# A change to a kernel

A Trainium2 kernel in Tile for eight cores. Each change is traced through the code before it is run; then its result is given, and at the end why.

## The inputs

From the reference program:

~~~python
kernel_name = 'mk_macaron_d1_jaxref_r8_17dc33'
~~~

The reference program's inputs, by name, type and shape, before any split over the cores:

~~~text
L0_attn_x: bfloat16 [8, 512, 128]
L0_attn_W_attn: bfloat16 [384, 128]
L0_attn_W_proj: bfloat16 [128, 128]
L0_attn_lora_attn_A: bfloat16 [128, 64]
L0_attn_lora_attn_B: bfloat16 [64, 384]
L0_attn_lora_proj_A: bfloat16 [128, 64]
L0_attn_lora_proj_B: bfloat16 [64, 128]
L0_attn_bn_gamma: bfloat16 [384]
L0_attn_bn_beta: bfloat16 [384]
L0_ffn_gate_w: bfloat16 [32, 128]
L0_ffn_gate_up_w: bfloat16 [32, 128, 128]
L0_ffn_down_w: bfloat16 [32, 128, 64]
~~~

## The kernel

This version passes the check below.

~~~python
import concourse.bass as bass
import concourse.tile as tile
from concourse import mybir
from concourse.masks import make_identity
F32 = mybir.dt.float32
BF16 = mybir.dt.bfloat16
ALU = mybir.AluOpType
ACT = mybir.ActivationFunctionType
AX = mybir.AxisListType
PSUM = bass.MemoryType.PSUM
EPS = 1e-5
NEG = -1.0e30
def input_shard_spec():
    return {"L0_attn_x": (("core_a", "core_b", "hbm"), None, None)}
def kernel(tc, ins, outs):
    nc = tc.nc
    P = 128
    NT = 4
    x_in = ins["L0_attn_x"]
    out = outs[0]
    groups = [list(range(8))]
    from contextlib import ExitStack
    with ExitStack() as st:
        cst = st.enter_context(tc.sbuf_pool(name="cst", bufs=1))
        wk = st.enter_context(tc.sbuf_pool(name="wk", bufs=1))
        rot = st.enter_context(tc.sbuf_pool(name="rot", bufs=4))
        pg = st.enter_context(tc.tile_pool(name="pg", bufs=2, space=PSUM))
        pu = st.enter_context(tc.tile_pool(name="pu", bufs=2, space=PSUM))
        py = st.enter_context(tc.tile_pool(name="py", bufs=1, space=PSUM))
        pm = st.enter_context(tc.tile_pool(name="pm", bufs=3, space=PSUM))
        x_sb = cst.tile([P, NT, 128], BF16, name="x_sb")
        nc.sync.dma_start(out=x_sb[:], in_=x_in[0].rearrange("(i p) c -> p i c", p=P))
        gate_sb = cst.tile([32, 128], BF16, name="gate_sb")
        nc.scalar.dma_start(out=gate_sb[:], in_=ins["L0_ffn_gate_w"][:, :])
        wgu = cst.tile([P, 2, 16, 128], BF16, name="wgu")
        gu_d = ins["L0_ffn_gate_up_w"]
        for jh in range(2):
            for g in range(2):
                src = gu_d[:, g * 64:(g + 1) * 64, :].rearrange(
                    "e (k j) h -> e k j h", k=4)[:, :, jh * 8:(jh + 1) * 8, :]
                eng = nc.sync if g == 0 else nc.scalar
                eng.dma_start(out=wgu[:, g, jh * 8:(jh + 1) * 8, :], in_=src)
        dwn = cst.tile([P, 32, 64], BF16, name="dwn")
        nc.sync.dma_start(out=dwn[:], in_=ins["L0_ffn_down_w"].rearrange("e h d -> h e d"))
        wat = cst.tile([P, 3, 128], BF16, name="wat")
        nc.scalar.dma_start(out=wat[:], in_=ins["L0_attn_W_attn"].rearrange("(i j) c -> i j c", j=3))
        la = cst.tile([P, 64], BF16, name="la")
        nc.sync.dma_start(out=la[:], in_=ins["L0_attn_lora_attn_A"][:, :])
        lb = cst.tile([64, 384], BF16, name="lb")
        nc.scalar.dma_start(out=lb[:], in_=ins["L0_attn_lora_attn_B"][:, :])
        wpr = cst.tile([P, 128], BF16, name="wpr")
        nc.sync.dma_start(out=wpr[:], in_=ins["L0_attn_W_proj"][:, :])
        pa = cst.tile([P, 64], BF16, name="pa")
        nc.scalar.dma_start(out=pa[:], in_=ins["L0_attn_lora_proj_A"][:, :])
        pb = cst.tile([64, 128], BF16, name="pb")
        nc.sync.dma_start(out=pb[:], in_=ins["L0_attn_lora_proj_B"][:, :])
        gam = cst.tile([P, 3], BF16, name="gam")
        bet = cst.tile([P, 3], BF16, name="bet")
        with nc.allow_non_contiguous_dma("gamma/beta"):
            nc.scalar.dma_start(out=gam[:], in_=ins["L0_attn_bn_gamma"].rearrange("(g p) -> p g", p=P))
            nc.sync.dma_start(out=bet[:], in_=ins["L0_attn_bn_beta"].rearrange("(g p) -> p g", p=P))
        ident = cst.tile([P, 128], BF16, name="ident")
        make_identity(nc, ident[:])
        identf = cst.tile([P, 128], F32, name="identf")
        nc.gpsimd.tensor_copy(identf[:], ident[:])
        mask = cst.tile([P, 128], BF16, name="mask")
        nc.gpsimd.memset(mask[:], 0.0)
        nc.gpsimd.affine_select(out=mask[:], in_=mask[:], pattern=[[-1, 128]],
                                compare_op=ALU.is_ge, fill=NEG, base=0, channel_multiplier=1)
        mhalf = cst.tile([P, NT], F32, name="mhalf")
        nc.gpsimd.memset(mhalf[:], -0.5)
        gateT = cst.tile([P, 32], BF16, name="gateT")
        ps = pm.tile([P, 32], BF16, tag="m")
        nc.tensor.transpose(ps[:], gate_sb[:], ident[:32, :32])
        nc.vector.tensor_copy(gateT[:], ps[:])
        wT = cst.tile([P, 2, 16, 128], BF16, name="wT")
        dT = cst.tile([P, 16, 128], BF16, name="dT")
        k = 0
        for jh in range(2):
            for g in range(2):
                ps = pm.tile([P, 8, 128], BF16, tag="m")
                for j in range(8):
                    nc.tensor.transpose(ps[:, j, :], wgu[:, g, jh * 8 + j, :], ident[:])
                if g == 0:
                    nc.scalar.copy(wT[:, g, jh * 8:(jh + 1) * 8, :], ps[:])
                else:
                    nc.vector.tensor_copy(wT[:, g, jh * 8:(jh + 1) * 8, :], ps[:])
        dwv = dwn[:].rearrange("h e (k j) -> h j (e k)", k=4)
        for jh in range(2):
            ps = pm.tile([P, 8, 128], BF16, tag="m")
            for j in range(8):
                nc.tensor.transpose(ps[:, j, :], dwv[:, jh * 8 + j, :], ident[:])
            nc.any.tensor_copy(dT[:, jh * 8:(jh + 1) * 8, :], ps[:])
        laT = cst.tile([64, 128], BF16, name="laT")
        ps = pm.tile([64, 128], BF16, tag="m")
        nc.tensor.transpose(ps[:], la[:], ident[:])
        nc.vector.tensor_copy(laT[:], ps[:])
        ps = pm.tile([P, 384], F32, tag="m")
        nc.tensor.matmul(ps[:], laT[:], lb[:], start=True, stop=True)
        wm = cst.tile([P, 3, 128], BF16, name="wm")
        nc.vector.tensor_tensor(wm[:].rearrange("p j c -> p (j c)"), ps[:],
                                wat[:].rearrange("p j c -> p (j c)"), op=ALU.add)
        wmT = cst.tile([P, 128, 3], BF16, name="wmT")
        ps = pm.tile([P, 3, 128], BF16, tag="m")
        for j in range(3):
            nc.tensor.transpose(ps[:, j, :], wm[:, j, :], ident[:])
        nc.vector.tensor_copy(wmT[:].rearrange("p i j -> p j i"), ps[:])
        wmTf = wmT[:].rearrange("p i j -> p (i j)")
        paT = cst.tile([64, 128], BF16, name="paT")
        ps = pm.tile([64, 128], BF16, tag="m")
        nc.tensor.transpose(ps[:], pa[:], ident[:])
        nc.vector.tensor_copy(paT[:], ps[:])
        ps = pm.tile([P, 128], F32, tag="m")
        nc.tensor.matmul(ps[:], wpr[:], ident[:], start=True, stop=False)
        nc.tensor.matmul(ps[:], pb[:], paT[:], start=False, stop=True)
        wmpT = cst.tile([P, 128], BF16, name="wmpT")
        nc.vector.tensor_copy(wmpT[:], ps[:])
        ps = pm.tile([P, 128], F32, tag="m")
        nc.tensor.matmul(ps[:], wpr[:], wmpT[:], start=True, stop=True)
        wcT = cst.tile([P, 128], BF16, name="wcT")
        nc.vector.tensor_copy(wcT[:], ps[:])
        def layernorm_T(src, nm):
            st6 = wk.tile([P, NT, 6], F32, name="st6" + nm)
            mv = wk.tile([P, NT, 2], F32, name="mv" + nm)
            ve = wk.tile([P, NT], F32, name="ve" + nm)
            rs = wk.tile([P, NT], F32, name="rs" + nm)
            z = wk.tile([P, NT, 128], BF16, name="z" + nm)
            zT = wk.tile([P, NT, 128], BF16, name="zT" + nm)
            for i in range(NT):
                nc.vector.bn_stats(out=st6[:, i, :], in_=src[:, i, :])
            for i in range(NT):
                nc.vector.bn_aggr(out=mv[:, i, :], in_=st6[:, i, :])
            nc.vector.tensor_scalar_add(ve[:], mv[:, :, 1], EPS)
            nc.gpsimd.tensor_tensor(rs[:], ve[:], mhalf[:], op=ALU.pow)
            pz = pm.tile([P, NT, 128], BF16, tag="m")
            for i in range(NT):
                nc.vector.tensor_scalar(z[:, i, :], src[:, i, :], mv[:, i, 0:1], rs[:, i:i + 1],
                                        op0=ALU.subtract, op1=ALU.mult)
                nc.tensor.transpose(pz[:, i, :], z[:, i, :], ident[:])
            nc.vector.tensor_copy(zT[:], pz[:])
            return zT
        def ffn(src, nm):
            zT = layernorm_T(src, nm)
            zTf = zT[:].rearrange("p i t -> p (i t)")
            pl = pm.tile([P, NT, 32], F32, tag="m")
            for i in range(NT):
                nc.tensor.matmul(pl[:, i, :], zT[:, i, :], gateT[:], start=True, stop=True)
            lg = wk.tile([P, NT, 32], F32, name="lg" + nm)
            nc.vector.tensor_copy(lg[:], pl[:])
            m8 = wk.tile([P, NT, 8], F32, name="m8" + nm)
            rep = wk.tile([P, NT, 32], F32, name="rep" + nm)
            for i in range(NT):
                nc.vector.max(out=m8[:, i, :], in_=lg[:, i, :])
                nc.vector.match_replace(out=rep[:, i, :], in_to_replace=m8[:, i, :],
                                        in_values=lg[:, i, :], imm_value=NEG)
            ex = wk.tile([P, NT, 32], F32, name="ex" + nm)
            nc.vector.tensor_tensor(lg[:], lg[:], m8[:, :, 0:1].to_broadcast([P, NT, 32]), op=ALU.subtract)
            nc.scalar.activation(ex[:], lg[:], ACT.Exp)
            nc.vector.scalar_tensor_tensor(ex[:], rep[:], 0.1 * NEG, ex[:], op0=ALU.is_lt, op1=ALU.mult)
            sm = wk.tile([P, NT], F32, name="sm" + nm)
            nc.vector.tensor_reduce(out=sm[:], in_=ex[:], axis=AX.X, op=ALU.add)
            nc.vector.tensor_scalar_mul(sm[:], sm[:], 2.0)
            rc = wk.tile([P, NT], F32, name="rc" + nm)
            nc.vector.reciprocal(rc[:], sm[:])
            cb = wk.tile([P, NT, 32], BF16, name="cb" + nm)
            nc.vector.tensor_tensor(cb[:], ex[:], rc[:].unsqueeze(2).to_broadcast([P, NT, 32]), op=ALU.mult)
            cbx = wk.tile([P, NT, 32, 4], BF16, name="cbx" + nm)
            nc.vector.tensor_copy(cbx[:], cb[:].unsqueeze(3).to_broadcast([P, NT, 32, 4]))
            pw = pm.tile([P, NT, 128], BF16, tag="m")
            for i in range(NT):
                nc.tensor.transpose(pw[:, i, :], cbx[:, i, :, :].rearrange("p e k -> p (e k)"), ident[:])
            wbc = wk.tile([P, 512], BF16, name="wbc" + nm)
            nc.vector.tensor_copy(wbc[:], pw[:].rearrange("p i t -> p (i t)"))
            y = py.tile([P, NT, 128], F32, tag="y")
            for j in range(16):
                g = pg.tile([P, 512], F32, tag="g")
                u = pu.tile([P, 512], F32, tag="u")
                nc.tensor.matmul(g[:], wT[:, 0, j, :], zTf, start=True, stop=True)
                nc.tensor.matmul(u[:], wT[:, 1, j, :], zTf, start=True, stop=True)
                s = rot.tile([P, 512], BF16, tag="s")
                nc.scalar.activation(s[:], g[:], ACT.Silu)
                t = rot.tile([P, 512], BF16, tag="t")
                nc.vector.tensor_tensor(t[:], s[:], u[:], op=ALU.mult)
                h = rot.tile([P, 512], BF16, tag="h")
                nc.vector.tensor_tensor(h[:], t[:], wbc[:], op=ALU.mult)
                for i in range(NT):
                    nc.tensor.matmul(y[:, i, :], h[:, i * 128:(i + 1) * 128], dT[:, j, :],
                                     start=(j == 0 and i == 0), stop=(j == 15), skip_group_check=True)
            return y
        y1 = ffn(x_sb, "a")
        x1 = wk.tile([P, NT, 128], F32, name="x1")
        nc.vector.tensor_tensor(x1[:], x_sb[:], y1[:], op=ALU.add)
        zT = layernorm_T(x1, "b")
        zTf = zT[:].rearrange("p i t -> p (i t)")
        stats = wk.tile([P, 6], F32, name="stats")
        xkv = wk.tile([P, 2, 512], BF16, name="xkv")
        pq = []
        for c in range(3):
            ps = pm.tile([P, 512], F32, tag="m")
            nc.tensor.matmul(ps[:], wmTf[:, c * 128:(c + 1) * 128], zTf, start=True, stop=True)
            pq.append(ps)
            st6 = wk.tile([P, 6], F32, name=f"bst{c}")
            mv = wk.tile([P, 2], F32, name=f"bmv{c}")
            nc.vector.bn_stats(out=st6[:], in_=ps[:])
            nc.vector.bn_aggr(out=mv[:], in_=st6[:])
            nc.vector.tensor_copy(stats[:, c:c + 1], mv[:, 0:1])
            nc.vector.scalar_tensor_tensor(stats[:, 3 + c:4 + c], mv[:, 0:1], mv[:, 0:1], mv[:, 1:2],
                                           op0=ALU.mult, op1=ALU.add)
            if c > 0:
                nc.scalar.copy(xkv[:, c - 1, :], ps[:])
        xq = wk.tile([P, 512], F32, name="xq")
        nc.scalar.copy(xq[:], pq[0][:])
        pst = pm.tile([6, 128], F32, tag="m")
        nc.tensor.transpose(pst[:], stats[:], identf[:])
        mine = wk.tile([6, 128], F32, name="mine")
        nc.vector.tensor_copy(mine[:], pst[:])
        every = wk.tile([6, 8, 128], F32, name="every")
        with tc.collective(replica_groups=groups, shared_outs=[every[:]], sems=1) as cc:
            (recv,) = cc.sems
            inc = cc.remote_dma_broadcast_einops(every[:], mine[:], remote_sem=recv, repeat="R p f -> S p R f")
            cc.wait_inc(recv, inc, acquire=[every[:]])
        pst = pm.tile([P, 6], F32, tag="m")
        for r in range(8):
            nc.tensor.matmul(pst[:], every[:, r, :], identf[:6, :6], start=(r == 0), stop=(r == 7))
        gs = wk.tile([P, 6], F32, name="gs")
        nc.vector.tensor_scalar_mul(gs[:], pst[:], 0.125)
        msq = wk.tile([P, 3], F32, name="msq")
        nc.vector.tensor_tensor(msq[:], gs[:, 0:3], gs[:, 0:3], op=ALU.mult)
        var = wk.tile([P, 3], F32, name="var")
        nc.vector.tensor_tensor(var[:], gs[:, 3:6], msq[:], op=ALU.subtract)
        nc.vector.tensor_scalar(var[:], var[:], 0.0, EPS, op0=ALU.max, op1=ALU.add)
        rstd = wk.tile([P, 3], F32, name="rstd")
        nc.gpsimd.tensor_tensor(rstd[:], var[:], mhalf[:, 0:3], op=ALU.pow)
        av = wk.tile([P, 3], F32, name="av")
        nc.vector.tensor_tensor(av[:], rstd[:], gam[:], op=ALU.mult)
        bv = wk.tile([P, 3], F32, name="bv")
        nc.vector.tensor_tensor(bv[:], gs[:, 0:3], av[:], op=ALU.mult)
        nc.vector.tensor_tensor(bv[:], bet[:], bv[:], op=ALU.subtract)
        ak = wk.tile([P, 1], F32, name="ak")
        nc.vector.tensor_scalar_mul(ak[:], av[:, 1:2], float(128 ** -0.5))
        qs = wk.tile([P, 2], F32, name="qs")
        nc.vector.tensor_scalar(qs[:, 0:1], av[:, 0:1], ak[:], None, op0=ALU.mult)
        nc.vector.tensor_scalar(qs[:, 1:2], bv[:, 0:1], ak[:], None, op0=ALU.mult)
        qe = wk.tile([P, 512], BF16, name="qe")
        nc.vector.tensor_scalar(qe[:], xq[:], qs[:, 0:1], qs[:, 1:2], op0=ALU.mult, op1=ALU.add)
        wca = wk.tile([P, 128], BF16, name="wca")
        nc.vector.tensor_scalar(wca[:], wcT[:], av[:, 2:3], None, op0=ALU.mult)
        vp = wk.tile([P, NT, 130], BF16, name="vp")
        nc.gpsimd.memset(vp[:, :, 128:129], 1.0)
        ps = pm.tile([P, NT, 128], F32, tag="m")
        for i in range(NT):
            nc.tensor.matmul(ps[:, i, :], xkv[:, 1, i * 128:(i + 1) * 128], wca[:], start=True, stop=True)
        nc.vector.tensor_copy(vp[:, :, 0:128], ps[:])
        bvb = wk.tile([P, 128], BF16, name="bvb")
        nc.vector.tensor_copy(bvb[:], bv[:, 2:3].to_broadcast([P, 128]))
        ps = pm.tile([P, 128], F32, tag="m")
        nc.tensor.matmul(ps[:], bvb[:], wcT[:], start=True, stop=True)
        x1b = wk.tile([P, NT, 128], F32, name="x1b")
        nc.vector.tensor_tensor(x1b[:], x1[:], ps[:].unsqueeze(1).to_broadcast([P, NT, 128]), op=ALU.add)
        x2 = wk.tile([P, NT, 128], F32, name="x2")
        for i in range(NT):
            n = (i + 1) * 128
            ss = pg.tile([P, 512], F32, tag="g")
            nc.tensor.matmul(ss[:, :n], qe[:, i * 128:(i + 1) * 128], xkv[:, 0, :n], start=True, stop=False)
            nc.tensor.matmul(ss[:, n - 128:n], ident[:], mask[:], start=False, stop=True)
            nm = rot.tile([P, 1], F32, tag="nm")
            nc.vector.tensor_reduce(out=nm[:], in_=ss[:, :n], axis=AX.X, op=ALU.max)
            nc.vector.tensor_scalar_mul(nm[:], nm[:], -1.0)
            p = rot.tile([P, 512], BF16, tag="p")
            nc.scalar.activation(p[:, :n], ss[:, :n], ACT.Exp, bias=nm[:])
            pp = pu.tile([P, 512], BF16, tag="u")
            for b in range(i + 1):
                nc.tensor.transpose(pp[:, b * 128:(b + 1) * 128], p[:, b * 128:(b + 1) * 128], ident[:])
            pT = rot.tile([P, 512], BF16, tag="pT")
            nc.vector.tensor_copy(pT[:, :n], pp[:, :n])
            po = pm.tile([P, 130], F32, tag="m")
            for b in range(i + 1):
                nc.tensor.matmul(po[:, :129], pT[:, b * 128:(b + 1) * 128], vp[:, b, :129],
                                 start=(b == 0), stop=(b == i))
            ri = rot.tile([P, 1], F32, tag="ri")
            nc.vector.reciprocal(ri[:], po[:, 128:129])
            nc.vector.scalar_tensor_tensor(x2[:, i, :], po[:, 0:128], ri[:], x1b[:, i, :],
                                           op0=ALU.mult, op1=ALU.add)
        y2 = ffn(x2, "c")
        res = wk.tile([P, 512], BF16, name="res")
        nc.vector.tensor_tensor(res[:], x2[:].rearrange("p i c -> p (i c)"),
                                y2[:].rearrange("p i c -> p (i c)"), op=ALU.add)
        allr = wk.tile([P, 8, 512], BF16, name="allr")
        with tc.collective(replica_groups=groups, shared_outs=[allr[:]], sems=1) as cc:
            (recv,) = cc.sems
            inc = cc.remote_dma_broadcast_einops(allr[:], res[:], remote_sem=recv, repeat="R p f -> S p R f")
            cc.wait_inc(recv, inc, acquire=[allr[:]])
        nc.sync.dma_start(out=out.rearrange("r (i p) c -> p r i c", p=P),
                          in_=allr[:].rearrange("p r (i c) -> p r i c", i=NT))
~~~

## The check

Each version is built for the chip and then run in the instruction-level simulator with its race detector on. The run must end, and the outputs must be finite and agree with the reference within bounds. A version can fail by a data race, a semaphore race, a deadlock, NaN or inf, wrong values, a read of memory that it has not written, or a refusal by the build. The simulator fills memory that was never written with NaN and refuses most reads of bytes that still belong to an earlier tile. Tile gives a tile its slot at its first write; tiles of one tag take their slots in the order in which the code first writes them, while other ready work may be reordered; a deadlock over slots is found when the kernel is built. The race detector takes semaphore waits and drains, with what follows from them, as order. Queue order serves between TensorE's matmuls and transposes, except in the row-tile case below; on another engine it does not order a compute instruction's write after an earlier compute instruction's read, whatever the distance. It also counts as data races, when nothing orders them, two engines on one PSUM bank and 32-partition quadrant, reads included; two matmuls from different row tiles of one tiling mode into one bank and quadrant; and two Pool instructions in which different Q7 cores both read or both write the same 16 partitions, the cores being counted from each operand's start partition. A wait on an engine's compute instruction covers its earlier compute instructions. Most reads of SBUF or PSUM bytes last written under another tensor's name are refused, padding included.

## Change 1, to the kernel above

~~~diff
--- before.py
+++ after.py
@@ -10,12 +10,11 @@
 PSUM = bass.MemoryType.PSUM
 EPS = 1e-5
 NEG = -1.0e30
+P = 128
 def input_shard_spec():
     return {"L0_attn_x": (("core_a", "core_b", "hbm"), None, None)}
 def kernel(tc, ins, outs):
     nc = tc.nc
-    P = 128
-    NT = 4
     x_in = ins["L0_attn_x"]
     out = outs[0]
     groups = [list(range(8))]
@@ -23,13 +22,14 @@
     with ExitStack() as st:
         cst = st.enter_context(tc.sbuf_pool(name="cst", bufs=1))
         wk = st.enter_context(tc.sbuf_pool(name="wk", bufs=1))
-        rot = st.enter_context(tc.sbuf_pool(name="rot", bufs=4))
+        rot = st.enter_context(tc.sbuf_pool(name="rot", bufs=8))
         pg = st.enter_context(tc.tile_pool(name="pg", bufs=2, space=PSUM))
         pu = st.enter_context(tc.tile_pool(name="pu", bufs=2, space=PSUM))
-        py = st.enter_context(tc.tile_pool(name="py", bufs=1, space=PSUM))
-        pm = st.enter_context(tc.tile_pool(name="pm", bufs=3, space=PSUM))
-        x_sb = cst.tile([P, NT, 128], BF16, name="x_sb")
-        nc.sync.dma_start(out=x_sb[:], in_=x_in[0].rearrange("(i p) c -> p i c", p=P))
+        py = st.enter_context(tc.tile_pool(name="py", bufs=2, space=PSUM))
+        pm = st.enter_context(tc.tile_pool(name="pm", bufs=2, space=PSUM))
+        x_sb = cst.tile([P, 2, 2, 128], BF16, name="x_sb")
+        nc.sync.dma_start(out=x_sb[:].rearrange("p h i c -> p h (i c)"),
+                          in_=x_in[0].rearrange("(h p i) c -> p h (i c)", h=2, i=2))
         gate_sb = cst.tile([32, 128], BF16, name="gate_sb")
         nc.scalar.dma_start(out=gate_sb[:], in_=ins["L0_ffn_gate_w"][:, :])
         wgu = cst.tile([P, 2, 16, 128], BF16, name="wgu")
@@ -43,252 +43,360 @@
         dwn = cst.tile([P, 32, 64], BF16, name="dwn")
         nc.sync.dma_start(out=dwn[:], in_=ins["L0_ffn_down_w"].rearrange("e h d -> h e d"))
         wat = cst.tile([P, 3, 128], BF16, name="wat")
-        nc.scalar.dma_start(out=wat[:], in_=ins["L0_attn_W_attn"].rearrange("(i j) c -> i j c", j=3))
+        nc.sync.dma_start(out=wat[:], in_=ins["L0_attn_W_attn"].rearrange("(i j) c -> i j c", j=3))
         la = cst.tile([P, 64], BF16, name="la")
         nc.sync.dma_start(out=la[:], in_=ins["L0_attn_lora_attn_A"][:, :])
         lb = cst.tile([64, 384], BF16, name="lb")
-        nc.scalar.dma_start(out=lb[:], in_=ins["L0_attn_lora_attn_B"][:, :])
+        nc.sync.dma_start(out=lb[:], in_=ins["L0_attn_lora_attn_B"][:, :])
         wpr = cst.tile([P, 128], BF16, name="wpr")
         nc.sync.dma_start(out=wpr[:], in_=ins["L0_attn_W_proj"][:, :])
         pa = cst.tile([P, 64], BF16, name="pa")
-        nc.scalar.dma_start(out=pa[:], in_=ins["L0_attn_lora_proj_A"][:, :])
+        nc.sync.dma_start(out=pa[:], in_=ins["L0_attn_lora_proj_A"][:, :])
         pb = cst.tile([64, 128], BF16, name="pb")
         nc.sync.dma_start(out=pb[:], in_=ins["L0_attn_lora_proj_B"][:, :])
         gam = cst.tile([P, 3], BF16, name="gam")
         bet = cst.tile([P, 3], BF16, name="bet")
         with nc.allow_non_contiguous_dma("gamma/beta"):
-            nc.scalar.dma_start(out=gam[:], in_=ins["L0_attn_bn_gamma"].rearrange("(g p) -> p g", p=P))
+            nc.sync.dma_start(out=gam[:], in_=ins["L0_attn_bn_gamma"].rearrange("(g p) -> p g", p=P))
             nc.sync.dma_start(out=bet[:], in_=ins["L0_attn_bn_beta"].rearrange("(g p) -> p g", p=P))
         ident = cst.tile([P, 128], BF16, name="ident")
         make_identity(nc, ident[:])
+        epsb = cst.tile([P, 1], F32, name="epsb")
+        nc.gpsimd.memset(epsb[:], EPS)
+        mhalf = cst.tile([P, 4], F32, name="mhalf")
+        nc.gpsimd.memset(mhalf[:], -0.5)
         identf = cst.tile([P, 128], F32, name="identf")
         nc.gpsimd.tensor_copy(identf[:], ident[:])
-        mask = cst.tile([P, 128], BF16, name="mask")
-        nc.gpsimd.memset(mask[:], 0.0)
-        nc.gpsimd.affine_select(out=mask[:], in_=mask[:], pattern=[[-1, 128]],
-                                compare_op=ALU.is_ge, fill=NEG, base=0, channel_multiplier=1)
-        mhalf = cst.tile([P, NT], F32, name="mhalf")
-        nc.gpsimd.memset(mhalf[:], -0.5)
+        msk = cst.tile([P, 2, 2, 128], BF16, name="msk")
+        nc.gpsimd.memset(msk[:], 0.0)
+        for i in range(2):
+            for k in range(2):
+                nc.gpsimd.affine_select(out=msk[:, i, k, :], in_=msk[:, i, k, :], pattern=[[-1, 128]],
+                                        compare_op=ALU.is_ge, fill=NEG, base=(0 if k <= i else -1),
+                                        channel_multiplier=1)
+        wT = cst.tile([P, 2, 16, 128], BF16, name="wT")
+        dT = cst.tile([P, 16, 128], BF16, name="dT")
+        dwv = dwn[:].rearrange("h e (k j) -> h j (e k)", k=4)
+        def prep_w(q):
+            for g in range(2):
+                pool, tag = (pg, "g") if g == 0 else (pu, "u")
+                if q >= 2:
+                    pool, tag = pm, "m"
+                ps = pool.tile([P, 4, 128], BF16, tag=tag)
+                for j in range(4):
+                    nc.tensor.transpose(ps[:, j, :], wgu[:, g, q * 4 + j, :], ident[:])
+                if g == 0:
+                    nc.scalar.copy(wT[:, g, q * 4:(q + 1) * 4, :], ps[:])
+                else:
+                    nc.vector.tensor_copy(wT[:, g, q * 4:(q + 1) * 4, :], ps[:])
+        def prep_d(q):
+            ps = pm.tile([P, 8, 128], BF16, tag="m")
+            for j in range(8):
+                nc.tensor.transpose(ps[:, j, :], dwv[:, q * 8 + j, :], ident[:])
+            nc.scalar.copy(dT[:, q * 8:(q + 1) * 8, :], ps[:])
+        def ln_stats(src, n, nm):
+            st6 = wk.tile([P, n, 6], F32, name="st6" + nm)
+            mv = wk.tile([P, n, 2], F32, name="mv" + nm)
+            for i in range(n):
+                nc.vector.bn_stats(out=st6[:, i, :], in_=src[i])
+            for i in range(n):
+                nc.vector.bn_aggr(out=mv[:, i, :], in_=st6[:, i, :])
+            return mv
+        def ln_rstd(mv, n, nm, on_act):
+            rs = wk.tile([P, n], F32, name="rs" + nm)
+            nmr = wk.tile([P, n], F32, name="nmr" + nm)
+            if on_act:
+                lv = wk.tile([P, n], F32, name="lv" + nm)
+                nc.scalar.activation(lv[:], mv[:, :, 1], ACT.Ln, bias=epsb[:])
+                nc.scalar.activation(rs[:], lv[:], ACT.Exp, scale=-0.5)
+            else:
+                ve = wk.tile([P, n], F32, name="ve" + nm)
+                nc.vector.tensor_scalar_add(ve[:], mv[:, :, 1], EPS)
+                nc.gpsimd.tensor_tensor(rs[:], ve[:], mhalf[:, :n], op=ALU.pow)
+            nc.vector.scalar_tensor_tensor(nmr[:], mv[:, :, 0], -1.0, rs[:], op0=ALU.mult, op1=ALU.mult)
+            return rs, nmr
+        def ln_apply(src, mv, rs, nmr, o, zT, nm):
+            z = wk.tile([P, 2, 128], BF16, name="z" + nm)
+            pz = pm.tile([P, 2, 128], BF16, tag="m")
+            for i in range(2):
+                k = o + i
+                if i == 0:
+                    nc.vector.tensor_scalar(z[:, i, :], src[k], mv[:, k, 0:1], rs[:, k:k + 1],
+                                            op0=ALU.subtract, op1=ALU.mult)
+                else:
+                    nc.scalar.activation(z[:, i, :], src[k], ACT.Identity, bias=nmr[:, k:k + 1],
+                                         scale=rs[:, k:k + 1])
+                nc.tensor.transpose(pz[:, i, :], z[:, i, :], ident[:])
+            nc.vector.tensor_copy(zT, pz[:].rearrange("p i t -> p (i t)"))
         gateT = cst.tile([P, 32], BF16, name="gateT")
+        def router(zT, nm):
+            pl = pm.tile([P, 2, 32], F32, tag="m")
+            for i in range(2):
+                nc.tensor.matmul(pl[:, i, :], zT[:, i * 128:(i + 1) * 128], gateT[:], start=True, stop=True)
+            m8 = wk.tile([P, 2, 8], F32, name="m8" + nm)
+            rep = wk.tile([P, 2, 32], F32, name="rep" + nm)
+            lg = wk.tile([P, 2, 32], F32, name="lg" + nm)
+            nc.vector.tensor_copy(lg[:], pl[:])
+            for i in range(2):
+                nc.vector.max(out=m8[:, i, :], in_=lg[:, i, :])
+            for i in range(2):
+                nc.vector.match_replace(out=rep[:, i, :], in_to_replace=m8[:, i, :],
+                                        in_values=lg[:, i, :], imm_value=NEG)
+            nc.vector.tensor_tensor(lg[:], lg[:], m8[:, :, 0:1].to_broadcast([P, 2, 32]), op=ALU.subtract)
+            th = wk.tile([P, 2, 32], F32, name="th" + nm)
+            nc.scalar.activation(th[:], lg[:], ACT.Tanh, scale=0.5)
+            dn = wk.tile([P, 2, 32], F32, name="dn" + nm)
+            nc.vector.tensor_scalar(dn[:], th[:], -1.0, 1.0, op0=ALU.mult, op1=ALU.add)
+            nc.vector.reciprocal(dn[:], dn[:])
+            ex = wk.tile([P, 2, 32], F32, name="ex" + nm)
+            nc.vector.scalar_tensor_tensor(ex[:], th[:], 1.0, dn[:], op0=ALU.add, op1=ALU.mult)
+            nc.vector.scalar_tensor_tensor(ex[:], rep[:], 0.1 * NEG, ex[:], op0=ALU.is_lt, op1=ALU.mult)
+            sm = wk.tile([P, 2], F32, name="sm" + nm)
+            nc.vector.tensor_reduce(out=sm[:], in_=ex[:], axis=AX.X, op=ALU.add)
+            nc.vector.tensor_scalar_mul(sm[:], sm[:], 2.0)
+            nc.vector.reciprocal(sm[:], sm[:])
+            cb = wk.tile([P, 2, 32], BF16, name="cb" + nm)
+            nc.vector.tensor_tensor(cb[:], ex[:], sm[:].unsqueeze(2).to_broadcast([P, 2, 32]), op=ALU.mult)
+            cbx = wk.tile([P, 2, 32, 4], BF16, name="cbx" + nm)
+            nc.gpsimd.tensor_copy(cbx[:], cb[:].unsqueeze(3).to_broadcast([P, 2, 32, 4]))
+            pw = pm.tile([P, 2, 128], BF16, tag="m")
+            for i in range(2):
+                nc.tensor.transpose(pw[:, i, :], cbx[:, i, :, :].rearrange("p e k -> p (e k)"), ident[:])
+            wbc = wk.tile([P, 256], BF16, name="wbc" + nm)
+            nc.vector.tensor_copy(wbc[:], pw[:].rearrange("p i t -> p (i t)"))
+            return wbc
+        def ffn_step(jj, zT, wbc, y, started, act_u, pool_h):
+            g = pg.tile([P, 2, 256], F32, tag="g")
+            u = pu.tile([P, 2, 256], F32, tag="u")
+            for b in range(2):
+                nc.tensor.matmul(g[:, b, :], wT[:, 0, 2 * jj + b, :], zT, start=True, stop=True)
+            for b in range(2):
+                nc.tensor.matmul(u[:, b, :], wT[:, 1, 2 * jj + b, :], zT, start=True, stop=True)
+            s = rot.tile([P, 2, 256], BF16, tag="s")
+            nc.scalar.activation(s[:], g[:], ACT.Silu)
+            t = rot.tile([P, 2, 256], BF16, tag="t")
+            if act_u:
+                ub = rot.tile([P, 2, 256], BF16, tag="ub")
+                nc.scalar.copy(ub[:], u[:])
+                nc.vector.tensor_tensor(t[:], s[:], ub[:], op=ALU.mult)
+            else:
+                nc.vector.tensor_tensor(t[:], s[:], u[:], op=ALU.mult)
+            h = rot.tile([P, 2, 256], BF16, tag="h")
+            eng = nc.gpsimd if pool_h else nc.vector
+            eng.tensor_tensor(h[:], t[:], wbc[:].unsqueeze(1).to_broadcast([P, 2, 256]), op=ALU.mult)
+            for b in range(2):
+                for i in range(2):
+                    nc.tensor.matmul(y[:, i, :], h[:, b, i * 128:(i + 1) * 128], dT[:, 2 * jj + b, :],
+                                     start=(not started and jj == 0 and b == 0 and i == 0),
+                                     stop=(jj == 7 and b == 1), skip_group_check=True)
+        POOL_H = (0, 2, 4, 6)
+        ACT_U = (2, 5)
+        x_t = [x_sb[:, 0, 0, :], x_sb[:, 0, 1, :], x_sb[:, 1, 0, :], x_sb[:, 1, 1, :]]
+        mv = ln_stats(x_t, 4, "a")
+        rs, nmr = ln_rstd(mv, 4, "a", True)
         ps = pm.tile([P, 32], BF16, tag="m")
         nc.tensor.transpose(ps[:], gate_sb[:], ident[:32, :32])
         nc.vector.tensor_copy(gateT[:], ps[:])
-        wT = cst.tile([P, 2, 16, 128], BF16, name="wT")
-        dT = cst.tile([P, 16, 128], BF16, name="dT")
-        k = 0
-        for jh in range(2):
-            for g in range(2):
-                ps = pm.tile([P, 8, 128], BF16, tag="m")
-                for j in range(8):
-                    nc.tensor.transpose(ps[:, j, :], wgu[:, g, jh * 8 + j, :], ident[:])
-                if g == 0:
-                    nc.scalar.copy(wT[:, g, jh * 8:(jh + 1) * 8, :], ps[:])
+        prep_w(0)
+        zTa = [wk.tile([P, 256], BF16, name=f"zTa{h}") for h in range(2)]
+        ln_apply(x_t, mv, rs, nmr, 0, zTa[0][:], "a0")
+        ln_apply(x_t, mv, rs, nmr, 2, zTa[1][:], "a1")
+        prep_w(1)
+        ys = [py.tile([P, 2, 128], F32, tag="y", name=f"y1_{h}") for h in range(2)]
+        for h in range(2):
+            nc.tensor.matmul(ys[h][:].rearrange("p i c -> p (i c)"), ident[:],
+                             x_sb[:, h].rearrange("p i c -> p (i c)"),
+                             start=True, stop=False, skip_group_check=True)
+        wb0 = router(zTa[0], "a0")
+        wb1 = None
+        for jj in range(8):
+            ffn_step(jj, zTa[0][:], wb0, ys[0], True, jj in ACT_U, jj in POOL_H)
+            if jj in (1, 3):
+                prep_w(2 + jj // 2)
+            if jj in (0, 2):
+                prep_d(jj // 2)
+            if jj == 5:
+                wb1 = router(zTa[1], "a1")
+        wm = cst.tile([P, 3, 128], BF16, name="wm")
+        wmT = cst.tile([P, 128, 3], BF16, name="wmT")
+        wcT = cst.tile([P, 128], BF16, name="wcT")
+        wmTf = wmT[:].rearrange("p i j -> p (i j)")
+        def prep_attn():
+            laT = cst.tile([64, 128], BF16, name="laT")
+            ps = pm.tile([64, 128], BF16, tag="m")
+            nc.tensor.transpose(ps[:], la[:], ident[:])
+            nc.scalar.copy(laT[:], ps[:])
+            ps = pm.tile([P, 384], F32, tag="m")
+            nc.tensor.matmul(ps[:], ident[:], wat[:].rearrange("p j c -> p (j c)"), start=True, stop=False)
+            nc.tensor.matmul(ps[:], laT[:], lb[:], start=False, stop=True)
+            nc.scalar.copy(wm[:].rearrange("p j c -> p (j c)"), ps[:])
+            ps = pm.tile([P, 3, 128], BF16, tag="m")
+            for j in range(3):
+                nc.tensor.transpose(ps[:, j, :], wm[:, j, :], ident[:])
+            nc.scalar.copy(wmT[:].rearrange("p i j -> p j i"), ps[:])
+        def prep_proj():
+            paT = cst.tile([64, 128], BF16, name="paT")
+            ps = pm.tile([64, 128], BF16, tag="m")
+            nc.tensor.transpose(ps[:], pa[:], ident[:])
+            nc.vector.tensor_copy(paT[:], ps[:])
+            ps = pm.tile([P, 128], F32, tag="m")
+            nc.tensor.matmul(ps[:], wpr[:], ident[:], start=True, stop=False)
+            nc.tensor.matmul(ps[:], pb[:], paT[:], start=False, stop=True)
+            wmpT = cst.tile([P, 128], BF16, name="wmpT")
+            nc.vector.tensor_copy(wmpT[:], ps[:])
+            ps = pm.tile([P, 128], F32, tag="m")
+            nc.tensor.matmul(ps[:], wpr[:], wmpT[:], start=True, stop=True)
+            nc.vector.tensor_copy(wcT[:], ps[:])
+        xq = wk.tile([P, 512], F32, name="xq")
+        xkv = wk.tile([P, 2, 512], BF16, name="xkv")
+        bst = wk.tile([P, 3, 2, 6], F32, name="bst")
+        zTb = wk.tile([P, 2, 256], BF16, name="zTb")
+        def qkv(h):
+            src = [ys[h][:, 0, :], ys[h][:, 1, :]]
+            mv = ln_stats(src, 2, f"b{h}")
+            rs, nmr = ln_rstd(mv, 2, f"b{h}", False)
+            ln_apply(src, mv, rs, nmr, 0, zTb[:, h, :], f"b{h}")
+            for c in range(3):
+                if h == 0:
+                    ps = pm.tile([P, 256], F32, tag="m")
                 else:
-                    nc.vector.tensor_copy(wT[:, g, jh * 8:(jh + 1) * 8, :], ps[:])
-        dwv = dwn[:].rearrange("h e (k j) -> h j (e k)", k=4)
-        for jh in range(2):
-            ps = pm.tile([P, 8, 128], BF16, tag="m")
-            for j in range(8):
-                nc.tensor.transpose(ps[:, j, :], dwv[:, jh * 8 + j, :], ident[:])
-            nc.any.tensor_copy(dT[:, jh * 8:(jh + 1) * 8, :], ps[:])
-        laT = cst.tile([64, 128], BF16, name="laT")
-        ps = pm.tile([64, 128], BF16, tag="m")
-        nc.tensor.transpose(ps[:], la[:], ident[:])
-        nc.vector.tensor_copy(laT[:], ps[:])
-        ps = pm.tile([P, 384], F32, tag="m")
-        nc.tensor.matmul(ps[:], laT[:], lb[:], start=True, stop=True)
-        wm = cst.tile([P, 3, 128], BF16, name="wm")
-        nc.vector.tensor_tensor(wm[:].rearrange("p j c -> p (j c)"), ps[:],
-                                wat[:].rearrange("p j c -> p (j c)"), op=ALU.add)
-        wmT = cst.tile([P, 128, 3], BF16, name="wmT")
-        ps = pm.tile([P, 3, 128], BF16, tag="m")
-        for j in range(3):
-            nc.tensor.transpose(ps[:, j, :], wm[:, j, :], ident[:])
-        nc.vector.tensor_copy(wmT[:].rearrange("p i j -> p j i"), ps[:])
-        wmTf = wmT[:].rearrange("p i j -> p (i j)")
-        paT = cst.tile([64, 128], BF16, name="paT")
-        ps = pm.tile([64, 128], BF16, tag="m")
-        nc.tensor.transpose(ps[:], pa[:], ident[:])
-        nc.vector.tensor_copy(paT[:], ps[:])
-        ps = pm.tile([P, 128], F32, tag="m")
-        nc.tensor.matmul(ps[:], wpr[:], ident[:], start=True, stop=False)
-        nc.tensor.matmul(ps[:], pb[:], paT[:], start=False, stop=True)
-        wmpT = cst.tile([P, 128], BF16, name="wmpT")
-        nc.vector.tensor_copy(wmpT[:], ps[:])
-        ps = pm.tile([P, 128], F32, tag="m")
-        nc.tensor.matmul(ps[:], wpr[:], wmpT[:], start=True, stop=True)
-        wcT = cst.tile([P, 128], BF16, name="wcT")
-        nc.vector.tensor_copy(wcT[:], ps[:])
-        def layernorm_T(src, nm):
-            st6 = wk.tile([P, NT, 6], F32, name="st6" + nm)
-            mv = wk.tile([P, NT, 2], F32, name="mv" + nm)
-            ve = wk.tile([P, NT], F32, name="ve" + nm)
-            rs = wk.tile([P, NT], F32, name="rs" + nm)
-            z = wk.tile([P, NT, 128], BF16, name="z" + nm)
-            zT = wk.tile([P, NT, 128], BF16, name="zT" + nm)
-            for i in range(NT):
-                nc.vector.bn_stats(out=st6[:, i, :], in_=src[:, i, :])
-            for i in range(NT):
-                nc.vector.bn_aggr(out=mv[:, i, :], in_=st6[:, i, :])
-            nc.vector.tensor_scalar_add(ve[:], mv[:, :, 1], EPS)
-            nc.gpsimd.tensor_tensor(rs[:], ve[:], mhalf[:], op=ALU.pow)
-            pz = pm.tile([P, NT, 128], BF16, tag="m")
-            for i in range(NT):
-                nc.vector.tensor_scalar(z[:, i, :], src[:, i, :], mv[:, i, 0:1], rs[:, i:i + 1],
-                                        op0=ALU.subtract, op1=ALU.mult)
-                nc.tensor.transpose(pz[:, i, :], z[:, i, :], ident[:])
-            nc.vector.tensor_copy(zT[:], pz[:])
-            return zT
-        def ffn(src, nm):
-            zT = layernorm_T(src, nm)
-            zTf = zT[:].rearrange("p i t -> p (i t)")
-            pl = pm.tile([P, NT, 32], F32, tag="m")
-            for i in range(NT):
-                nc.tensor.matmul(pl[:, i, :], zT[:, i, :], gateT[:], start=True, stop=True)
-            lg = wk.tile([P, NT, 32], F32, name="lg" + nm)
-            nc.vector.tensor_copy(lg[:], pl[:])
-            m8 = wk.tile([P, NT, 8], F32, name="m8" + nm)
-            rep = wk.tile([P, NT, 32], F32, name="rep" + nm)
-            for i in range(NT):
-                nc.vector.max(out=m8[:, i, :], in_=lg[:, i, :])
-                nc.vector.match_replace(out=rep[:, i, :], in_to_replace=m8[:, i, :],
-                                        in_values=lg[:, i, :], imm_value=NEG)
-            ex = wk.tile([P, NT, 32], F32, name="ex" + nm)
-            nc.vector.tensor_tensor(lg[:], lg[:], m8[:, :, 0:1].to_broadcast([P, NT, 32]), op=ALU.subtract)
-            nc.scalar.activation(ex[:], lg[:], ACT.Exp)
-            nc.vector.scalar_tensor_tensor(ex[:], rep[:], 0.1 * NEG, ex[:], op0=ALU.is_lt, op1=ALU.mult)
-            sm = wk.tile([P, NT], F32, name="sm" + nm)
-            nc.vector.tensor_reduce(out=sm[:], in_=ex[:], axis=AX.X, op=ALU.add)
-            nc.vector.tensor_scalar_mul(sm[:], sm[:], 2.0)
-            rc = wk.tile([P, NT], F32, name="rc" + nm)
-            nc.vector.reciprocal(rc[:], sm[:])
-            cb = wk.tile([P, NT, 32], BF16, name="cb" + nm)
-            nc.vector.tensor_tensor(cb[:], ex[:], rc[:].unsqueeze(2).to_broadcast([P, NT, 32]), op=ALU.mult)
-            cbx = wk.tile([P, NT, 32, 4], BF16, name="cbx" + nm)
-            nc.vector.tensor_copy(cbx[:], cb[:].unsqueeze(3).to_broadcast([P, NT, 32, 4]))
-            pw = pm.tile([P, NT, 128], BF16, tag="m")
-            for i in range(NT):
-                nc.tensor.transpose(pw[:, i, :], cbx[:, i, :, :].rearrange("p e k -> p (e k)"), ident[:])
-            wbc = wk.tile([P, 512], BF16, name="wbc" + nm)
-            nc.vector.tensor_copy(wbc[:], pw[:].rearrange("p i t -> p (i t)"))
-            y = py.tile([P, NT, 128], F32, tag="y")
-            for j in range(16):
-                g = pg.tile([P, 512], F32, tag="g")
-                u = pu.tile([P, 512], F32, tag="u")
-                nc.tensor.matmul(g[:], wT[:, 0, j, :], zTf, start=True, stop=True)
-                nc.tensor.matmul(u[:], wT[:, 1, j, :], zTf, start=True, stop=True)
-                s = rot.tile([P, 512], BF16, tag="s")
-                nc.scalar.activation(s[:], g[:], ACT.Silu)
-                t = rot.tile([P, 512], BF16, tag="t")
-                nc.vector.tensor_tensor(t[:], s[:], u[:], op=ALU.mult)
-                h = rot.tile([P, 512], BF16, tag="h")
-                nc.vector.tensor_tensor(h[:], t[:], wbc[:], op=ALU.mult)
-                for i in range(NT):
-                    nc.tensor.matmul(y[:, i, :], h[:, i * 128:(i + 1) * 128], dT[:, j, :],
-                                     start=(j == 0 and i == 0), stop=(j == 15), skip_group_check=True)
-            return y
-        y1 = ffn(x_sb, "a")
-        x1 = wk.tile([P, NT, 128], F32, name="x1")
-        nc.vector.tensor_tensor(x1[:], x_sb[:], y1[:], op=ALU.add)
-        zT = layernorm_T(x1, "b")
-        zTf = zT[:].rearrange("p i t -> p (i t)")
-        stats = wk.tile([P, 6], F32, name="stats")
-        xkv = wk.tile([P, 2, 512], BF16, name="xkv")
-        pq = []
+                    pool, tag = ((pg, "g"), (pg, "g"), (pu, "u"))[c]
+                    ps = pool.tile([P, 256], F32, tag=tag)
+                nc.tensor.matmul(ps[:], wmTf[:, c * 128:(c + 1) * 128], zTb[:, h, :], start=True, stop=True)
+                nc.vector.bn_stats(out=bst[:, c, h, :], in_=ps[:])
+                if c == 0:
+                    nc.scalar.copy(xq[:, h * 256:(h + 1) * 256], ps[:])
+                else:
+                    nc.scalar.copy(xkv[:, c - 1, h * 256:(h + 1) * 256], ps[:])
+        for jj in range(8):
+            ffn_step(jj, zTa[1][:], wb1, ys[1], True, jj in ACT_U, jj in POOL_H)
+            if jj == 0:
+                prep_attn()
+            if jj == 2:
+                qkv(0)
+            if jj == 4:
+                prep_proj()
+        qkv(1)
+        stats = wk.tile([P, 9], F32, name="stats")
         for c in range(3):
-            ps = pm.tile([P, 512], F32, tag="m")
-            nc.tensor.matmul(ps[:], wmTf[:, c * 128:(c + 1) * 128], zTf, start=True, stop=True)
-            pq.append(ps)
-            st6 = wk.tile([P, 6], F32, name=f"bst{c}")
-            mv = wk.tile([P, 2], F32, name=f"bmv{c}")
-            nc.vector.bn_stats(out=st6[:], in_=ps[:])
-            nc.vector.bn_aggr(out=mv[:], in_=st6[:])
-            nc.vector.tensor_copy(stats[:, c:c + 1], mv[:, 0:1])
-            nc.vector.scalar_tensor_tensor(stats[:, 3 + c:4 + c], mv[:, 0:1], mv[:, 0:1], mv[:, 1:2],
-                                           op0=ALU.mult, op1=ALU.add)
-            if c > 0:
-                nc.scalar.copy(xkv[:, c - 1, :], ps[:])
-        xq = wk.tile([P, 512], F32, name="xq")
-        nc.scalar.copy(xq[:], pq[0][:])
-        pst = pm.tile([6, 128], F32, tag="m")
+            nc.vector.bn_aggr(out=stats[:, 2 * c:2 * c + 2], in_=bst[:, c].rearrange("p h s -> p (h s)"))
+        nc.vector.tensor_tensor(stats[:, 6:9], stats[:, 0:6:2], stats[:, 0:6:2], op=ALU.mult)
+        sel9 = cst.tile([72, 9], F32, name="sel9")
+        nc.vector.tensor_reduce(out=sel9[:], in_=identf[:72, :72].rearrange("p (r s) -> p s r", s=9),
+                                axis=AX.X, op=ALU.add)
+        sel = cst.tile([72, 6], F32, name="sel")
+        nc.vector.tensor_scalar_mul(sel[:, 0:3], sel9[:, 0:6:2], 0.125)
+        nc.vector.tensor_tensor(sel[:, 3:6], sel9[:, 1:6:2], sel9[:, 6:9], op=ALU.add)
+        nc.vector.tensor_scalar_mul(sel[:, 3:6], sel[:, 3:6], 0.125)
+        pst = pm.tile([9, 128], F32, tag="m")
         nc.tensor.transpose(pst[:], stats[:], identf[:])
-        mine = wk.tile([6, 128], F32, name="mine")
+        mine = wk.tile([9, 128], F32, name="mine")
         nc.vector.tensor_copy(mine[:], pst[:])
-        every = wk.tile([6, 8, 128], F32, name="every")
+        every = wk.tile([72, 128], F32, name="every")
         with tc.collective(replica_groups=groups, shared_outs=[every[:]], sems=1) as cc:
             (recv,) = cc.sems
-            inc = cc.remote_dma_broadcast_einops(every[:], mine[:], remote_sem=recv, repeat="R p f -> S p R f")
+            inc = cc.remote_dma_broadcast_einops(every[:], mine[:], remote_sem=recv, repeat="R p f -> S (R p) f")
             cc.wait_inc(recv, inc, acquire=[every[:]])
         pst = pm.tile([P, 6], F32, tag="m")
-        for r in range(8):
-            nc.tensor.matmul(pst[:], every[:, r, :], identf[:6, :6], start=(r == 0), stop=(r == 7))
+        nc.tensor.matmul(pst[:], every[:], sel[:], start=True, stop=True)
         gs = wk.tile([P, 6], F32, name="gs")
-        nc.vector.tensor_scalar_mul(gs[:], pst[:], 0.125)
+        nc.vector.tensor_copy(gs[:], pst[:])
         msq = wk.tile([P, 3], F32, name="msq")
         nc.vector.tensor_tensor(msq[:], gs[:, 0:3], gs[:, 0:3], op=ALU.mult)
         var = wk.tile([P, 3], F32, name="var")
         nc.vector.tensor_tensor(var[:], gs[:, 3:6], msq[:], op=ALU.subtract)
-        nc.vector.tensor_scalar(var[:], var[:], 0.0, EPS, op0=ALU.max, op1=ALU.add)
+        nc.vector.tensor_scalar_max(var[:], var[:], 0.0)
         rstd = wk.tile([P, 3], F32, name="rstd")
-        nc.gpsimd.tensor_tensor(rstd[:], var[:], mhalf[:, 0:3], op=ALU.pow)
+        nc.scalar.activation(var[:], var[:], ACT.Ln, bias=epsb[:])
+        nc.scalar.activation(rstd[:], var[:], ACT.Exp, scale=-0.5)
+        gsc = cst.tile([P, 3], F32, name="gsc")
+        nc.gpsimd.tensor_copy(gsc[:], gam[:])
+        nc.gpsimd.tensor_scalar_mul(gsc[:, 1:2], gsc[:, 1:2], float(128 ** -0.5))
+        betf = cst.tile([P, 3], F32, name="betf")
+        nc.gpsimd.tensor_copy(betf[:], bet[:])
         av = wk.tile([P, 3], F32, name="av")
-        nc.vector.tensor_tensor(av[:], rstd[:], gam[:], op=ALU.mult)
-        bv = wk.tile([P, 3], F32, name="bv")
-        nc.vector.tensor_tensor(bv[:], gs[:, 0:3], av[:], op=ALU.mult)
-        nc.vector.tensor_tensor(bv[:], bet[:], bv[:], op=ALU.subtract)
-        ak = wk.tile([P, 1], F32, name="ak")
-        nc.vector.tensor_scalar_mul(ak[:], av[:, 1:2], float(128 ** -0.5))
-        qs = wk.tile([P, 2], F32, name="qs")
-        nc.vector.tensor_scalar(qs[:, 0:1], av[:, 0:1], ak[:], None, op0=ALU.mult)
-        nc.vector.tensor_scalar(qs[:, 1:2], bv[:, 0:1], ak[:], None, op0=ALU.mult)
+        nc.vector.tensor_tensor(av[:], rstd[:], gsc[:], op=ALU.mult)
+        qa = wk.tile([P, 1], F32, name="qa")
+        nc.vector.tensor_tensor(qa[:], av[:, 0:1], av[:, 1:2], op=ALU.mult)
+        qb = wk.tile([P, 1], F32, name="qb")
+        nc.vector.tensor_tensor(qb[:], betf[:, 0:1], av[:, 1:2], op=ALU.mult)
+        qn = wk.tile([P, 1], F32, name="qn")
+        nc.vector.scalar_tensor_tensor(qn[:], gs[:, 0:1], qa[:], qb[:], op0=ALU.mult, op1=ALU.subtract)
         qe = wk.tile([P, 512], BF16, name="qe")
-        nc.vector.tensor_scalar(qe[:], xq[:], qs[:, 0:1], qs[:, 1:2], op0=ALU.mult, op1=ALU.add)
+        for h in range(2):
+            nc.vector.tensor_scalar(qe[:, h * 256:(h + 1) * 256], xq[:, h * 256:(h + 1) * 256],
+                                    qa[:], qn[:], op0=ALU.mult, op1=ALU.subtract)
         wca = wk.tile([P, 128], BF16, name="wca")
         nc.vector.tensor_scalar(wca[:], wcT[:], av[:, 2:3], None, op0=ALU.mult)
-        vp = wk.tile([P, NT, 130], BF16, name="vp")
+        vp = wk.tile([P, 4, 130], BF16, name="vp")
         nc.gpsimd.memset(vp[:, :, 128:129], 1.0)
-        ps = pm.tile([P, NT, 128], F32, tag="m")
-        for i in range(NT):
-            nc.tensor.matmul(ps[:, i, :], xkv[:, 1, i * 128:(i + 1) * 128], wca[:], start=True, stop=True)
-        nc.vector.tensor_copy(vp[:, :, 0:128], ps[:])
+        pv = pm.tile([P, 4, 128], F32, tag="m")
+        for i in range(4):
+            nc.tensor.matmul(pv[:, i, :], xkv[:, 1, i * 128:(i + 1) * 128], wca[:], start=True, stop=True)
+        for h in range(2):
+            nc.scalar.copy(vp[:, 2 * h:2 * h + 2, 0:128], pv[:, 2 * h:2 * h + 2, :])
+        x1b = wk.tile([P, 4, 128], F32, name="x1b")
+        bv = wk.tile([P, 1], F32, name="bv")
+        nc.vector.scalar_tensor_tensor(bv[:], gs[:, 2:3], av[:, 2:3], betf[:, 2:3], op0=ALU.mult, op1=ALU.subtract)
         bvb = wk.tile([P, 128], BF16, name="bvb")
-        nc.vector.tensor_copy(bvb[:], bv[:, 2:3].to_broadcast([P, 128]))
-        ps = pm.tile([P, 128], F32, tag="m")
-        nc.tensor.matmul(ps[:], bvb[:], wcT[:], start=True, stop=True)
-        x1b = wk.tile([P, NT, 128], F32, name="x1b")
-        nc.vector.tensor_tensor(x1b[:], x1[:], ps[:].unsqueeze(1).to_broadcast([P, NT, 128]), op=ALU.add)
-        x2 = wk.tile([P, NT, 128], F32, name="x2")
-        for i in range(NT):
-            n = (i + 1) * 128
+        nc.vector.tensor_scalar(bvb[:], bv[:].to_broadcast([P, 128]), -1.0, None, op0=ALU.mult)
+        for h in range(2):
+            nc.tensor.matmul(ys[h][:], bvb[:], wcT[:].unsqueeze(1).to_broadcast([P, 2, 128]),
+                             start=False, stop=True, skip_group_check=True)
+            nc.scalar.copy(x1b[:, 2 * h:2 * h + 2, :], ys[h][:])
+        x2 = wk.tile([P, 4, 128], F32, name="x2")
+        def attn_tile(k):
+            h, i = k // 2, k % 2
+            n = 256 * (h + 1)
             ss = pg.tile([P, 512], F32, tag="g")
-            nc.tensor.matmul(ss[:, :n], qe[:, i * 128:(i + 1) * 128], xkv[:, 0, :n], start=True, stop=False)
-            nc.tensor.matmul(ss[:, n - 128:n], ident[:], mask[:], start=False, stop=True)
+            nc.tensor.matmul(ss[:, :n], qe[:, k * 128:(k + 1) * 128], xkv[:, 0, :n], start=True, stop=False)
+            nc.tensor.matmul(ss[:, n - 256:n], ident[:], msk[:, i].rearrange("p k t -> p (k t)"),
+                             start=False, stop=True)
             nm = rot.tile([P, 1], F32, tag="nm")
-            nc.vector.tensor_reduce(out=nm[:], in_=ss[:, :n], axis=AX.X, op=ALU.max)
-            nc.vector.tensor_scalar_mul(nm[:], nm[:], -1.0)
+            nc.vector.tensor_reduce(out=nm[:], in_=ss[:, :n], axis=AX.X, op=ALU.max, negate=True)
             p = rot.tile([P, 512], BF16, tag="p")
             nc.scalar.activation(p[:, :n], ss[:, :n], ACT.Exp, bias=nm[:])
             pp = pu.tile([P, 512], BF16, tag="u")
-            for b in range(i + 1):
+            for b in range(n // 128):
                 nc.tensor.transpose(pp[:, b * 128:(b + 1) * 128], p[:, b * 128:(b + 1) * 128], ident[:])
             pT = rot.tile([P, 512], BF16, tag="pT")
             nc.vector.tensor_copy(pT[:, :n], pp[:, :n])
             po = pm.tile([P, 130], F32, tag="m")
-            for b in range(i + 1):
+            for b in range(n // 128):
                 nc.tensor.matmul(po[:, :129], pT[:, b * 128:(b + 1) * 128], vp[:, b, :129],
-                                 start=(b == 0), stop=(b == i))
+                                 start=(b == 0), stop=(b == n // 128 - 1))
             ri = rot.tile([P, 1], F32, tag="ri")
             nc.vector.reciprocal(ri[:], po[:, 128:129])
-            nc.vector.scalar_tensor_tensor(x2[:, i, :], po[:, 0:128], ri[:], x1b[:, i, :],
+            nc.vector.scalar_tensor_tensor(x2[:, k, :], po[:, 0:128], ri[:], x1b[:, k, :],
                                            op0=ALU.mult, op1=ALU.add)
-        y2 = ffn(x2, "c")
-        res = wk.tile([P, 512], BF16, name="res")
-        nc.vector.tensor_tensor(res[:], x2[:].rearrange("p i c -> p (i c)"),
-                                y2[:].rearrange("p i c -> p (i c)"), op=ALU.add)
-        allr = wk.tile([P, 8, 512], BF16, name="allr")
-        with tc.collective(replica_groups=groups, shared_outs=[allr[:]], sems=1) as cc:
-            (recv,) = cc.sems
-            inc = cc.remote_dma_broadcast_einops(allr[:], res[:], remote_sem=recv, repeat="R p f -> S p R f")
-            cc.wait_inc(recv, inc, acquire=[allr[:]])
-        nc.sync.dma_start(out=out.rearrange("r (i p) c -> p r i c", p=P),
-                          in_=allr[:].rearrange("p r (i c) -> p r i c", i=NT))
+        zTc = wk.tile([P, 2, 256], BF16, name="zTc")
+        def ln3(h):
+            src = [x2[:, 2 * h + i, :] for i in range(2)]
+            mv = ln_stats(src, 2, f"c{h}")
+            rs, nmr = ln_rstd(mv, 2, f"c{h}", False)
+            ln_apply(src, mv, rs, nmr, 0, zTc[:, h, :], f"c{h}")
+        for k in range(4):
+            attn_tile(k)
+            if k == 1:
+                ln3(0)
+        ln3(1)
+        res = wk.tile([P, 2, 256], BF16, name="res")
+        allr = [wk.tile([P, 8, 256], BF16, name=f"allr{h}") for h in range(2)]
+        wb = router(zTc[:, 0, :], "c0")
+        wbn = None
+        for h in range(2):
+            y = py.tile([P, 2, 128], F32, tag="y")
+            for jj in range(8):
+                ffn_step(jj, zTc[:, h, :], wb, y, False, jj in ACT_U, jj in POOL_H)
+                if h == 0 and jj == 4:
+                    wbn = router(zTc[:, 1, :], "c1")
+            wb = wbn
+            nc.vector.tensor_tensor(res[:, h, :], x2[:, 2 * h:2 * h + 2, :].rearrange("p i c -> p (i c)"),
+                                    y[:].rearrange("p i c -> p (i c)"), op=ALU.add)
+            with tc.collective(replica_groups=groups, shared_outs=[allr[h][:]], sems=1) as cc:
+                (recv,) = cc.sems
+                inc = cc.remote_dma_broadcast_einops(allr[h][:], res[:, h, :], remote_sem=recv,
+                                                     repeat="R p f -> S p R f")
+                cc.wait_inc(recv, inc, acquire=[allr[h][:]])
+            nc.sync.dma_start(
+                out=out.rearrange("r (h p i) c -> h p r (i c)", h=2, i=2)[h], in_=allr[h][:])
~~~

### Trace

1. Hunks in order.
 - `P` becomes a module global and `NT` goes. `rot` goes from 4 to 8 buffers, `py` from 1 to 2, `pm` from 3 to 2.
 - `x_sb` becomes `[P, 2, 2, 128]` with token `h*256 + 2p + i`. Several loads move to the sync queue.
 - `mask` becomes `msk[P, 2, 2, 128]`. `epsb` is new.
 - Weight preparation becomes `prep_w(q)` (tags `g`, `u`, `m`) and `prep_d(q)` (tag `m`), called among FFN steps.
 - LayerNorm is split into `ln_stats`, `ln_rstd` and `ln_apply`. `router` uses Tanh. `ffn_step(jj, ...)` handles two hidden blocks and 256 tokens.
 - `ys` holds two PSUM accumulators seeded by an identity matmul. `qkv(h)` writes `xq`, `xkv` and `bst`.
 - Statistics travel as 9 rows into `every[72, 128]`, combined with `sel`. The attention affine algebra is regrouped.
 - The output is sent as two collectives into `allr[0]` and `allr[1]`.

2. PSUM banks: does the new pool split fit? The counts are `pg` 2, `pu` 2, `py` 2 and `pm` 2, so eight banks. The largest tiles, `[P, 2, 256]` F32 and `[P, 8, 128]` BF16, are each 2048 bytes, exactly one bank. It fits. No remaining line uses `NT`.

3. Token order and mask. Within a half, column `k*128 + t` is token `2t + k`, and the query at partition p of tile i is token `2p + i`. Causality needs `2t + k <= 2p + i`, so `t <= p` for `k <= i` and `t <= p - 1` otherwise. The line `base=(0 if k <= i else -1)` with pattern `[[-1, 128]]` and multiplier 1 keeps `p - t + base >= 0`, which is that condition. The mask is added on the last 256 columns, `ss[:, n - 256:n]`. The output pattern `"r (h p i) c -> h p r (i c)"` inverts the load's ordering.

4. Weight readiness in `ffn_step`, for `wT`. Step jj reads `wT[:, g, 2*jj + b, :]`.
 - `prep_w(0)` and `prep_w(1)` precede the loop and write blocks 0 to 7, which serve jj = 0 to 3.
 - `prep_w(2)` is called after jj = 1 and writes 8 to 11, which serve jj = 4 and 5.
 - `prep_w(3)` is called after jj = 3 and writes 12 to 15, which serve jj = 6 and 7.
 Every `wT` read has an earlier writer in code order.

5. The same question for `dT`. The second matmul of a step is `nc.tensor.matmul(y[:, i, :], h[:, b, i * 128:(i + 1) * 128], dT[:, 2 * jj + b, :], ...)`. At jj = 0 it reads `dT[:, 0, :]` and `dT[:, 1, :]`. Who writes them first?
 - The only writer of `dT` is `nc.scalar.copy(dT[:, q * 8:(q + 1) * 8, :], ps[:])` in `prep_d`.
 - Before the loop, from `ln_stats` on, the calls are `ln_stats`, `ln_rstd`, the gate transpose with its copy into `gateT`, `prep_w(0)`, two `ln_apply`, `prep_w(1)`, the two seed matmuls and `router(zTa[0], "a0")`. None of these writes `dT`.
 - Inside the loop `ffn_step(jj, zTa[0][:], wb0, ys[0], True, ...)` comes first, and afterwards `if jj in (0, 2): prep_d(jj // 2)`.
 - First trip: `ffn_step(0)` issues its four matmuls on `dT[:, 0:2]`, and only then `prep_d(0)` writes blocks 0 to 7.
 - Trips jj = 1, 2, 3 read blocks 2 to 7, after `prep_d(0)`. `prep_d(1)`, after jj = 2, writes 8 to 15, which are first read at jj = 4.
 So exactly the jj = 0 reads of blocks 0 and 1 have no earlier writer.

6. Could the scheduler rescue it by moving `prep_d(0)` ahead? Dependencies follow the traced access order. The read recorded first makes the later copy a write after a read, so the copy must follow the matmuls. Reordering of ready work cannot reverse that. In the replaced code the `dT` loop ran completely before the first `ffn` call; that order is gone. `dT` sits in `cst` with its own name, so no older contents of `dT` exist either. Moreover a tile obtains its slot at its first write, and this read comes before it. The fault occurs on every schedule: either the read is refused, or it takes the NaN that fills unwritten memory into `ys[0]`.

7. Accumulation in `ys`. The seed matmul has `start=True` over the 256 columns; later ones have `start=False`, so they add where the bits are set. The Trainium skill's PSUM page says that a matmul without `first_mm` adds where the bit is set and that `last_mm` has no effect, so the later `bvb` matmul on `ys[h]` adds properly too. In the final FFN, `start` is true only at jj = 0, b = 0, i = 0; i = 1 finds cleared bits and overwrites. This accumulation holds, apart from the operand of step 5.

8. Statistics. `stats` holds mean and variance at columns 2c and 2c + 1, and squared means at 6 to 8. `sel9[q, s]` is one where `q % 9 == s`. The columns `sel9[:, 0:6:2]` pick means, and `sel9[:, 1:6:2] + sel9[:, 6:9]` picks variance plus squared mean, each scaled by 0.125. The destination `S (R p) f` gives 72 rows, matching `every`. Then `msq` is subtracted as before. The values agree.

9. Affine algebra. `qn = mean*qa - qb` and `qe = xq*qa - qn` give `qa*(xq - mean) + qb`. `bv` is the negated bias, and `bvb` multiplies it by -1. `gsc[:, 1:2]` carries the 128 ** -0.5 factor into `qa` and `qb`. In the router, `(1 + th)/(1 - th)` with `th = tanh(x/2)` equals exp(x), and x is at most 0, so the denominator stays at least 1.

10. Engines and slots. GpSimd work (`h`, `cbx`, `gsc`, the pow) touches SBUF operands only. VectorE and ScalarE reads of one `ys` or `ps` bank are tracked by Tile as same-bank pairs. Tag `m` tiles are each evacuated shortly after being filled, so two slots cycle; in `router`, `pl` is copied out before `pw` is written. The `y` tiles of the last FFN reuse slots whose last reader is the `x1b` copy. No cycle appears.

11. Weighing. The `dT` read at jj = 0 is certain and is met in the first FFN step, long before any collective. It is a read of never-written memory; NaN in the outputs, or a build complaint about a tile read before it has a slot, would be other faces of the same fault. The printed lines do not show which message comes first, but the unwritten read is the most direct forecast. Nothing else found competes with it.

Verdict before the run: it reads memory that it has not written, or goes out of bounds (chance of passing: 4 in 100).

### Result

The version read memory that it had not written, or went out of bounds.

~~~text
concourse.bass_interp.WorkerFailure: Worker process crashed during simulation: 1 (exit code 1), 2 (exit code 1), 3 (exit code 1), 4 (exit code 1), 5 (exit code 1), 6 (exit code 1), 7 (exit code 1), 8 (exit code 1)
Worker 1 raised RuntimeError: Attempt to read data for sbuf tensor dT_168 (id: 24) accessed memory that's uninitialized
(The other workers' errors are in this exception's `raised`, and on stderr.)
~~~

## Trying a fix

Step 5 found this fault: the tensor `dT_168` in the message is `dT`, whose blocks 0 and 1 `ffn_step` reads at `jj` = 0. A repair has to place `prep_d(0)` before that step's reads of `dT`; moving both calls ahead of their step keeps the interleaving.

~~~diff
--- before.py
+++ after.py
@@ -211,9 +211,9 @@
         wb1 = None
         for jj in range(8):
+            if jj in (0, 2):
+                prep_d(jj // 2)
             ffn_step(jj, zTa[0][:], wb0, ys[0], True, jj in ACT_U, jj in POOL_H)
             if jj in (1, 3):
                 prep_w(2 + jj // 2)
-            if jj in (0, 2):
-                prep_d(jj // 2)
             if jj == 5:
                 wb1 = router(zTa[1], "a1")
~~~

`prep_d(0)` now writes blocks 0 to 7 before the first step, and `prep_d(1)` writes 8 to 15 before step 2, well ahead of `jj` = 4. The count of tag `m` tiles is unchanged, and each is copied out before its slot is needed again. The other late writers, `prep_w(2)`, `prep_w(3)`, `prep_attn`, `prep_proj`, `qkv(0)`, `ln3(0)` and the two routers called inside loops, precede their readers. The main risk is a second fault in the untested later part, such as the 72-row broadcast. Chance of passing: 85 in 100.

The patched version passed the check.

The run confirms that no read of unwritten memory is left and that the rest stays within the check's bounds; the patched version was not run on a chip. The patch cures the fault. It gives up issuing `prep_d(0)` behind step 0's matmuls. Moving `prep_d(1)` was not needed, since blocks 8 to 15 are first read at `jj` = 4; a single `prep_d(0)` before the loop, with `prep_d(1)` left after step 2, would also satisfy every read of `dT` in code order; that variant was not run.

## Why change 1 failed

The deciding rule is the check's refusal of a read of memory that the version has not written. Tile takes dependencies from accesses in the order in which the code makes them, so a writer called later is ordered behind the read. The original kernel was protected because it filled all of `dT` before its first `ffn` call.

A chip would be harmed: those matmuls would add the product with whatever bytes SBUF held into `ys[0]`, so nothing in the code makes the values there right. Not run on a chip.

The trace in hindsight. Step 5 decided it, and step 6 rightly closed the escape through reordering.

The failing run settles the doubt left in steps 6 and 11 over which face appears first: the build passed, and the simulator refused the read rather than letting NaN reach an output. That run stopped there, so it did not test the values of steps 3 and 7 to 9. The patched version leaves those lines as they were, and its pass bears them out within the check's bounds, as it does the engines and slots of step 10.

To carry over. When a setup loop is broken up and its pieces are called between the steps of a consuming loop, list for each piece the first step that reads its blocks, and check that the call comes before that read in code order. Where both fall in one trip, their order within it decides, as in the first trip here.
